# A change to a kernel

A Trainium2 kernel in Tile for eight cores. Each change is traced through the code before it is run; then its result is given, and at the end why.

## The inputs

From the reference program:

~~~python
kernel_name = 'mk_decoder_preln_d1_seqx_r4_e5970c'
~~~

The reference program's inputs, by name, type and shape, before any split over the cores:

~~~text
x: bfloat16 [4, 512, 512]
ctx_1024: bfloat16 [4, 512, 256]
L0_attn_Wqkv: bfloat16 [512, 6144]
L0_attn_Wz: bfloat16 [512, 2048]
L0_attn_Wb: bfloat16 [512, 16]
L0_attn_Wa: bfloat16 [512, 16]
L0_attn_conv_w: bfloat16 [6144, 1, 4]
L0_attn_A_log: bfloat16 [16]
L0_attn_dt_bias: bfloat16 [16]
L0_attn_norm_w: bfloat16 [128]
L0_attn_Wout: bfloat16 [2048, 512]
L0_xattn_Wq: bfloat16 [128, 256]
L0_xattn_bq: bfloat16 [128]
L0_xattn_Wk: bfloat16 [128, 256]
L0_xattn_bk: bfloat16 [128]
L0_ffn_A: bfloat16 [8, 64, 512]
L0_ffn_Bw: bfloat16 [8, 512, 64]
L0_ffn_Wg: bfloat16 [8, 512]
~~~

## The kernel

This version passes the check below.

~~~python
import numpy as np
import concourse.bass as bass
import concourse.tile as tile
from concourse import mybir
BF = mybir.dt.bfloat16
F32 = mybir.dt.float32
ACT = mybir.ActivationFunctionType
ALU = mybir.AluOpType
AX = mybir.AxisListType
NH = 8
NC = 4
NG = 4
P = 128
EPS6 = 1e-6
BATCH = ("core_a", "core_b")
LEVELS = [2, 4, 8, 16, 32, 64]
def input_shard_spec():
    return {
        "x": (BATCH, None, None),
        "ctx_1024": (BATCH, None, None),
        "L0_attn_Wz": (None, "hbm"),
        "L0_attn_Wb": (None, "hbm"),
        "L0_attn_Wa": (None, "hbm"),
        "L0_attn_A_log": ("hbm",),
        "L0_attn_dt_bias": ("hbm",),
        "L0_attn_Wout": ("hbm", None),
    }
def _consts():
    i = np.arange(P)
    ident = np.eye(P, dtype=np.float32)
    swap = np.zeros((P, P), np.float32)
    swap[i, (i + 64) % P] = 1.0
    upper = (i[:, None] <= i[None, :]).astype(np.float32)
    slower = (i[:, None] > i[None, :]).astype(np.float32)
    neg = np.where(i[:, None] <= i[None, :], 0.0, -30000.0).astype(np.float32)
    base = np.concatenate([ident, upper, slower, neg], axis=1)
    perm = np.stack([ident, swap])
    lm = []
    for s in [1] + LEVELS:
        bi = i[:, None] // s
        bt = i[None, :] // s
        lm.append(((bt % 2 == 1) & (bi == bt - 1)).astype(np.float32))
    ie = []
    for s in LEVELS:
        cols = i[(i // s) % 2 == 0]
        ie.append(ident[:, cols])
    return base, perm, np.concatenate(lm, axis=1), np.concatenate(ie, axis=1)
def kernel(tc: tile.TileContext, ins: dict, outs: list) -> None:
    nc = tc.nc
    ins = {k: v[tuple(slice(None) for _ in v.shape)] for k, v in ins.items()}
    x = ins["x"]
    ctx = ins["ctx_1024"]
    wqkv = ins["L0_attn_Wqkv"]
    out = outs[0][:, :, :]
    GROUPS = [list(range(8))]
    base_np, perm_np, lm_np, ie_np = _consts()
    import ml_dtypes
    bf = ml_dtypes.bfloat16
    base_d = nc.inline_tensor(base_np.astype(bf), name="c_base")
    perm_d = nc.inline_tensor(perm_np.astype(bf), name="c_perm")
    lm_d = nc.inline_tensor(lm_np.astype(bf), name="c_lm")
    ie_d = nc.inline_tensor(ie_np.astype(bf), name="c_ie")
    pid_s = nc.sync.partition_id()
    half_s = nc.sync.snap(pid_s % 2)
    pid_v = nc.vector.partition_id()
    partner_v = nc.vector.snap(((pid_v + 1) % 2) + (pid_v // 2) * 2)
    pools = []
    def pool(name, bufs, **kw):
        p = tc.tile_pool(name=name, bufs=bufs, **kw)
        r = p.__enter__()
        pools.append(p)
        return r
    cp = pool("const", 1)
    wp = pool("wts", 1)
    wk = pool("work", 2)
    sm = pool("small", 2)
    ps = pool("psum", 1, space=bass.MemoryType.PSUM)
    def psbig():
        return ps.tile([P, 512], F32, name="big", tag="big", bufs=3)
    def psinv():
        return ps.tile([P, 512], F32, name="inv", tag="inv", bufs=3)
    def pschain():
        return ps.tile([P, 512], F32, name="chain", tag="chain", bufs=2)
    def pstr():
        return ps.tile([P, 1024], BF, name="trp", tag="big", bufs=3)[:, 0:512]
    xt = cp.tile([P, NC, 512], BF, name="xt", tag="t4", bufs=3)
    xv = x[0].rearrange("(c p) d -> p c d", p=P)
    nc.sync.dma_start(out=xt[:, 0:2], in_=xv[:, 0:2])
    base = cp.tile([P, 4 * P], BF, name="base")
    nc.scalar.dma_start(out=base[:], in_=base_d[:, :])
    nc.sync.dma_start(out=xt[:, 2:4], in_=xv[:, 2:4])
    ident = base[:, 0:P]
    upper = base[:, P:2 * P]
    slower = base[:, 2 * P:3 * P]
    neg = base[:, 3 * P:4 * P]
    xwq = wk.tile([P, 2, 256], BF, name="xwq", tag="raw", bufs=8)
    nc.gpsimd.dma_start(out=xwq[:, 0, :], in_=ins["L0_xattn_Wq"])
    nc.gpsimd.dma_start(out=xwq[:, 1, :], in_=ins["L0_xattn_Wk"])
    ctxt = cp.tile([P, 4, 256], BF, name="ctxt", tag="t4", bufs=3)
    nc.gpsimd.dma_start(out=ctxt[:], in_=ctx[0].rearrange("(n p) c -> p n c", p=P))
    hp = cp.tile([P, 2, 8], BF, name="hp")
    nc.scalar.dma_start(out=hp[:, 0, :], in_=ins["L0_attn_A_log"].unsqueeze(0).broadcast_to([P, 8]))
    nc.scalar.dma_start(out=hp[:, 1, :], in_=ins["L0_attn_dt_bias"].unsqueeze(0).broadcast_to([P, 8]))
    wab = cp.tile([P, 4, 16], BF, name="wab")
    nc.scalar.dma_start(out=wab[:, :, 0:8], in_=ins["L0_attn_Wb"].rearrange("(k p) h -> p k h", p=P))
    nc.scalar.dma_start(out=wab[:, :, 8:16], in_=ins["L0_attn_Wa"].rearrange("(k p) h -> p k h", p=P))
    xb = cp.tile([P, 2], BF, name="xb")
    nc.scalar.dma_start(out=xb[:, 0:1], in_=ins["L0_xattn_bq"].unsqueeze(1))
    nc.scalar.dma_start(out=xb[:, 1:2], in_=ins["L0_xattn_bk"].unsqueeze(1))
    cw = wk.tile([24, P, 4], BF, name="cw", tag="raw", bufs=8)
    convw = ins["L0_attn_conv_w"].rearrange("(g e h p) o k -> g e h p (o k)", g=3, e=2, p=P)
    w3 = wqkv.rearrange("(k p) (g e c) -> p k g e c", p=P, g=3, e=2)
    wts = []
    def load_w(g):
        wt = wp.tile([P, 3, 4, 256], BF, name="wt", bufs=4)
        wts.append(wt)
        for q in (1, 2, 0):
            nc.sync.dma_start(
                out=wt[:, q],
                in_=w3[:, :, q, bass.ds(half_s, 1), g * 256:(g + 1) * 256].rearrange("p k e c -> p k (e c)"),
            )
            if g == 0:
                nc.sync.dma_start(
                    out=cw[q * 8:(q + 1) * 8],
                    in_=convw[q, bass.ds(half_s, 1)].rearrange("e h p k -> (e h) p k"),
                )
    load_w(0)
    lm = cp.tile([P, 7, P], BF, name="lm")
    nc.sync.dma_start(out=lm[:], in_=lm_d[:, :].rearrange("p (l f) -> p l f", l=7))
    ie = cp.tile([P, 6, 64], BF, name="ie")
    nc.sync.dma_start(out=ie[:], in_=ie_d[:, :].rearrange("p (l f) -> p l f", l=6))
    load_w(1)
    wz = cp.tile([P, 4, 1024], BF, name="wz", tag="b8", bufs=3)
    wzv = ins["L0_attn_Wz"].rearrange("(k p) c -> p k c", p=P)
    nc.sync.dma_start(out=wz[:, :, 0:512], in_=wzv[:, :, 0:512])
    perm = cp.tile([P, P], BF, name="perm")
    nc.sync.dma_start(out=perm[:], in_=perm_d[bass.ds(half_s, 1)].rearrange("e p f -> (e p) f"))
    load_w(2)
    load_w(3)
    nc.sync.dma_start(out=wz[:, :, 512:1024], in_=wzv[:, :, 512:1024])
    wo = cp.tile([P, NH, 512], BF, name="wo")
    nc.sync.dma_start(out=wo[:], in_=ins["L0_attn_Wout"].rearrange("(h p) d -> p h d", p=P))
    nw = cp.tile([P, 1], BF, name="nw")
    nc.sync.dma_start(out=nw[:], in_=ins["L0_attn_norm_w"].unsqueeze(1))
    wg = cp.tile([8, 512], BF, name="wg")
    nc.sync.dma_start(out=wg[:], in_=ins["L0_ffn_Wg"])
    xm = cp.tile([P, 2, 512], BF, name="xm")
    xh = x[0].rearrange("(r j e p) d -> r j p e d", r=2, j=2, e=2)
    for r in range(2):
        for j in range(2):
            nc.sync.dma_start(
                out=xm[j * 64:(j + 1) * 64, r],
                in_=xh[r, j, :, bass.ds(half_s, 1), :].rearrange("p e d -> p (e d)"),
            )
    fst = cp.tile([P, 2, 4, 512], BF, name="fst", tag="rx", bufs=2)
    fa = fst[:, 0]
    fb = fst[:, 1].rearrange("p m (e r) -> p m e r", e=8)
    nc.sync.dma_start(out=fa, in_=ins["L0_ffn_A"].rearrange("e r d -> (e r) d").rearrange("(m p) d -> p m d", p=P))
    for m in range(4):
        nc.sync.dma_start(out=fb[:, m], in_=ins["L0_ffn_Bw"][:, m * P:(m + 1) * P, :].rearrange("e o r -> o e r"))
    ones = cp.tile([P, P], BF, name="ones")
    nc.vector.memset(ones[:], 1.0)
    half_c = cp.tile([P, 8], F32, name="half_c")
    nc.vector.memset(half_c[:, 0:4], -0.5)
    nc.vector.memset(half_c[:, 4:8], 0.5)
    zt = [cp.tile([P, NC, P], BF, name="zt%d" % l) for l in range(6)]
    lo = [cp.tile([P, NC, P], BF, name="lo%d" % l) for l in range(6)]
    def presets():
        for l in range(6):
            nc.vector.memset(lo[l][:], 0.0)
            nc.vector.tensor_copy(out=zt[l][:], in_=ident.unsqueeze(1).broadcast_to([P, NC, P]))
    def layernorm(src, dst):
        st = sm.tile([P, 6], F32, name="lnst")
        mv = sm.tile([P, 2], F32, name="lnmv")
        rs = sm.tile([P, 1], F32, name="lnrs")
        nc.vector.bn_stats(out=st[:], in_=src)
        nc.vector.bn_aggr(out=mv[:], in_=st[:])
        nc.vector.tensor_scalar(out=rs[:], in0=mv[:, 1:2], scalar1=1e-5, scalar2=None, op0=ALU.add)
        nc.gpsimd.tensor_tensor(out=rs[:], in0=rs[:], in1=half_c[:, 0:1], op=ALU.pow)
        nc.vector.tensor_scalar(out=dst, in0=src, scalar1=mv[:, 0:1], scalar2=rs[:], op0=ALU.subtract, op1=ALU.mult)
    z0 = cp.tile([P, 1], F32, name="z0")
    eA = cp.tile([P, 8], F32, name="eA")
    nc.scalar.activation(out=eA[:], in_=hp[:, 0], func=ACT.Exp)
    warm = cp.tile([P, 8], F32, name="warm")
    nc.scalar.activation(out=warm[:], in_=eA[:], func=ACT.Softplus)
    xnT = cp.tile([P, 4, 512], BF, name="xnT")
    xn = cp.tile([P, NC, 512], BF, name="xn", tag="t4", bufs=3)
    lst = sm.tile([P, NC, 6], F32, name="lst", bufs=1)
    lmv = sm.tile([P, NC, 2], F32, name="lmv", bufs=1)
    lrs = sm.tile([P, NC], F32, name="lrs", bufs=1)
    for b in range(2):
        for c in (2 * b, 2 * b + 1):
            nc.vector.bn_stats(out=lst[:, c], in_=xt[:, c])
            nc.vector.bn_aggr(out=lmv[:, c], in_=lst[:, c])
        nc.vector.tensor_scalar(out=lrs[:, 2 * b:2 * b + 2], in0=lmv[:, 2 * b:2 * b + 2, 1], scalar1=1e-5, scalar2=None, op0=ALU.add)
        nc.gpsimd.tensor_tensor(out=lrs[:, 2 * b:2 * b + 2], in0=lrs[:, 2 * b:2 * b + 2], in1=half_c[:, 0:2], op=ALU.pow)
        for c in (2 * b, 2 * b + 1):
            nc.vector.tensor_scalar(out=xn[:, c], in0=xt[:, c], scalar1=lmv[:, c, 0:1], scalar2=lrs[:, c:c + 1], op0=ALU.subtract, op1=ALU.mult)
    for k in range(4):
        t = pstr()
        for c in range(NC):
            nc.tensor.transpose(t[:, c * P:(c + 1) * P], xn[:, c, k * P:(k + 1) * P], ident)
        if k % 2:
            nc.scalar.copy(out=xnT[:, k], in_=t[:])
        else:
            nc.vector.tensor_copy(out=xnT[:, k], in_=t[:])
    ctxT = [wk.tile([P, 512], BF, name="ctxT", tag="raw", bufs=8) for _ in range(2)]
    for cc in range(2):
        t = ps.tile([P, 1024], BF, name="trx", tag="chain", bufs=2)[:, 0:512]
        for n in range(4):
            nc.tensor.transpose(t[:, n * P:(n + 1) * P], ctxt[:, n, cc * P:(cc + 1) * P], ident)
        nc.scalar.copy(out=ctxT[cc][:], in_=t[:])
    xwT = wk.tile([P, 2, 2, P], BF, name="xwT", tag="raw", bufs=8)
    t = ps.tile([P, 1024], BF, name="trx", tag="chain", bufs=2)[:, 0:512]
    for w in range(2):
        for cc in range(2):
            nc.tensor.transpose(t[:, (w * 2 + cc) * P:(w * 2 + cc + 1) * P], xwq[:, w, cc * P:(cc + 1) * P], ident)
    nc.scalar.copy(out=xwT[:].rearrange("p a b f -> p (a b f)"), in_=t[:])
    xqk = cp.tile([P, 2, 512], BF, name="xqk", tag="t4", bufs=3)
    xbf = cp.tile([P, 2], F32, name="xbf")
    nc.vector.tensor_copy(out=xbf[:], in_=xb[:])
    for w in range(2):
        pp = pschain()
        for cc in range(2):
            nc.tensor.matmul(pp[:], lhsT=xwT[:, w, cc], rhs=ctxT[cc][:], start=(cc == 0), stop=(cc == 1))
        nc.scalar.activation(out=xqk[:, w], in_=pp[:], func=ACT.Identity, bias=xbf[:, w:w + 1])
    gp = psbig()
    for c in range(NC):
        for k in range(4):
            nc.tensor.matmul(gp[:, c * 16:(c + 1) * 16], lhsT=xnT[:, k, c * P:(c + 1) * P], rhs=wab[:, k], start=(k == 0), stop=(k == 3))
    gp3 = gp[:, 0:64].rearrange("p (c h) -> p c h", c=NC)
    sarg = cp.tile([P, NC, 16], F32, name="sarg")
    nc.vector.tensor_scalar(out=sarg[:, :, 0:8], in0=gp3[:, :, 0:8], scalar1=-1.0, scalar2=None, op0=ALU.mult)
    nc.vector.tensor_tensor(out=sarg[:, :, 8:16], in0=gp3[:, :, 8:16], in1=hp[:, 1].unsqueeze(1).broadcast_to([P, NC, 8]), op=ALU.add)
    sp = cp.tile([P, NC, 16], F32, name="sp")
    nc.scalar.activation(out=sp[:], in_=sarg[:], func=ACT.Softplus)
    beta = cp.tile([P, NH, NC], F32, name="beta")
    nc.scalar.activation(out=beta[:], in_=sp[:, :, 0:8].rearrange("p c h -> p h c"), func=ACT.Exp, scale=-1.0)
    nc.vector.tensor_scalar(out=z0[:], in0=beta[:, 0, 0:1], scalar1=2.0, scalar2=None, op0=ALU.is_gt)
    gneg = cp.tile([P, NH, NC], F32, name="gneg")
    nc.vector.tensor_tensor(out=gneg[:], in0=sp[:, :, 8:16].rearrange("p c h -> p h c"), in1=eA[:].unsqueeze(2).broadcast_to([P, NH, NC]), op=ALU.mult)
    gb = cp.tile([P, 32], BF, name="gb")
    nc.vector.tensor_scalar(out=gb[:], in0=gneg[:].rearrange("p h c -> p (h c)"), scalar1=-1.0, scalar2=None, op0=ALU.mult)
    gcol = psbig()
    nc.tensor.matmul(gcol[:, 0:32], lhsT=upper, rhs=gb[:], start=True, stop=True)
    nc.tensor.matmul(gcol[:, 32:64], lhsT=ones[:], rhs=gb[:], start=True, stop=True)
    nc.tensor.matmul(gcol[:, 64:96], lhsT=slower, rhs=gb[:], start=True, stop=True)
    gex = cp.tile([P, 96], F32, name="gex")
    nc.scalar.activation(out=gex[:], in_=gcol[:, 0:96], func=ACT.Exp)
    ngam = cp.tile([P, 32], F32, name="ngam")
    nc.vector.tensor_scalar(out=ngam[:], in0=gex[:, 0:32], scalar1=-1.0, scalar2=None, op0=ALU.mult)
    gC = gex[:, 32:64]
    eC = gex[:, 64:96]
    ET = cp.tile([P, NH, NC, P], BF, name="ET", tag="b8", bufs=3)
    GB = cp.tile([P, NH, NC, P], BF, name="GB", tag="b8", bufs=3)
    zb = cp.tile([P, 1], F32, name="zb")
    def decay(h):
        bt = wk.tile([P, NC, P], BF, name="bt", tag="raw", bufs=8)
        nc.vector.tensor_tensor(
            out=bt[:], in0=upper.unsqueeze(1).broadcast_to([P, NC, P]),
            in1=gb[:, h * 4:(h + 1) * 4].unsqueeze(2).broadcast_to([P, NC, P]), op=ALU.mult)
        btf = bt[:].rearrange("p c t -> p (c t)")
        e1 = psinv()
        nc.tensor.matmul(e1[:], lhsT=slower, rhs=btf, start=True, stop=False)
        nc.tensor.matmul(e1[:], lhsT=ident, rhs=neg.unsqueeze(1).broadcast_to([P, NC, P]), start=False, stop=True)
        nc.scalar.activation(out=ET[:, h].rearrange("p c t -> p (c t)"), in_=e1[:], func=ACT.Exp)
        e2 = psinv()
        nc.tensor.matmul(e2[:], lhsT=ones[:], rhs=btf, start=True, stop=True)
        nc.scalar.activation(out=GB[:, h].rearrange("p c t -> p (c t)"), in_=e2[:], func=ACT.Exp)
        if h == NH - 1:
            nc.vector.tensor_scalar(out=zb[:], in0=GB[:, h, 0, 0:1], scalar1=2.0, scalar2=None, op0=ALU.is_gt)
    attT = cp.tile([P, 4, 512], BF, name="attT")
    def softmax_part():
        att = cp.tile([P, 4, 512], BF, name="att", tag="t4", bufs=3)
        for m in range(4):
            pp = pschain()
            nc.tensor.matmul(pp[:], lhsT=xqk[:, 0, m * P:(m + 1) * P], rhs=xqk[:, 1], start=True, stop=True)
            mx = sm.tile([P, 1], F32, name="xmx")
            nc.vector.reduce_max(out=mx[:], in_=pp[:], axis=AX.X)
            nc.vector.tensor_scalar(out=mx[:], in0=mx[:], scalar1=-1.0, scalar2=z0[:], op0=ALU.mult, op1=ALU.add)
            ssum = sm.tile([P, 1], F32, name="xsum")
            ee = wk.tile([P, 512], BF, name="xee", tag="raw", bufs=8)
            nc.scalar.activation(out=ee[:], in_=pp[:], func=ACT.Exp, bias=mx[:], accum_out=ssum[:])
            rr = sm.tile([P, 1], F32, name="xrr")
            nc.vector.reciprocal(out=rr[:], in_=ssum[:])
            nc.vector.tensor_scalar(out=att[:, m], in0=ee[:], scalar1=rr[:], scalar2=None, op0=ALU.mult)
            yield 1.5
        for n in range(4):
            t = ps.tile([P, 1024], BF, name="trx", tag="chain", bufs=2)[:, 0:512]
            for m in range(4):
                nc.tensor.transpose(t[:, m * P:(m + 1) * P], att[:, m, n * P:(n + 1) * P], ident)
            nc.vector.tensor_copy(out=attT[:, n], in_=t[:])
            yield 3.0
    cwc = cp.tile([P, 24, 4], BF, name="cwc")
    def conv_cols():
        t = pstr()
        for k in range(4):
            nc.tensor.transpose(t[:, k * 24:(k + 1) * 24], cw[:, :, k], ident[0:24, 0:24])
        nc.vector.tensor_copy(out=cwc[:], in_=t[:, 0:96].rearrange("p (k t) -> p t k", k=4))
    def diags(g):
        dg = wp.tile([P, 3, 2, 4, P], BF, name="dg%d" % g)
        dgs[g] = dg
        for q in (1, 2, 0):
            for hh in range(2):
                ti = q * 8 + 2 * g + hh
                nc.gpsimd.tensor_tensor(
                    out=dg[:, q, hh], in0=ident.unsqueeze(1).broadcast_to([P, 4, P]),
                    in1=cwc[:, ti].unsqueeze(2).broadcast_to([P, 4, P]), op=ALU.mult)
                yield 1.2
    def ffn_weights():
        faT = cp.tile([P, 4, 512], BF, name="faT", tag="t4", bufs=3)
        fbT = cp.tile([P, 4, 512], BF, name="fbT", tag="t4", bufs=3)
        ffw.extend([faT, fbT])
        for k in range(4):
            t = pstr()
            for m in range(4):
                nc.tensor.transpose(t[:, m * P:(m + 1) * P], fa[:, m, k * P:(k + 1) * P], ident)
            nc.vector.tensor_copy(out=faT[:, k], in_=t[:])
            yield 3.0
        for k in range(4):
            t = pstr()
            for m in range(4):
                nc.tensor.transpose(t[:, m * P:(m + 1) * P], fb[:, m, 2 * k:2 * k + 2].rearrange("p e r -> p (e r)"), ident)
            nc.vector.tensor_copy(out=fbT[:, k], in_=t[:])
            yield 3.0
        wgT = cp.tile([P, 4, 8], BF, name="wgT")
        t = pstr()
        for k in range(4):
            nc.tensor.transpose(t[:, k * 8:(k + 1) * 8], wg[:, k * P:(k + 1) * P], ident[0:8, 0:8])
        nc.vector.tensor_copy(out=wgT[:].rearrange("p a b -> p (a b)"), in_=t[:, 0:32])
        ffw.append(wgT)
        yield 0.0
    KT, VS, KD, ATt, QG, TT, UU, MM, LTs, nsbs = {}, {}, {}, {}, {}, {}, {}, {}, {}, {}
    ZS = [cp.tile([P, 2, NH, P], BF, name="ZS%d" % i) for i in range(2)]
    oT = [cp.tile([P, NH, 2, 2, 64], BF, name="oT%d" % i) for i in range(2)]
    bcols, ermss = {}, {}
    tails = cp.tile([P, 4, 3, 2, 3], BF, name="tails")
    def project(u, q):
        r, g = u
        pp = psbig()
        for hh in range(2):
            for k in range(4):
                nc.tensor.matmul(pp[:, hh * 256:(hh + 1) * 256], lhsT=wts[g][:, q, k, hh * P:(hh + 1) * P], rhs=xnT[:, k, r * 256:(r + 1) * 256], start=(k == 0), stop=(k == 3))
        raw = wk.tile([P, 2, 260], BF, name="raw%d" % q, tag="raw", bufs=8)
        pv = pp[:].rearrange("p (h t) -> p h t", h=2)
        nc.scalar.copy(out=raw[:, :, 3:259], in_=pv)
        if r == 0:
            nc.vector.tensor_scalar(out=raw[:, :, 0:3], in0=pv[:, :, 0:3], scalar1=0.0, scalar2=None, op0=ALU.mult)
            nc.vector.tensor_copy(out=tails[:, g, q], in_=pv[:, :, 253:256])
        else:
            nc.vector.scalar_tensor_tensor(out=raw[:, :, 0:3], in0=pv[:, :, 0:3], scalar=0.0, in1=tails[:, g, q], op0=ALU.mult, op1=ALU.add)
        return raw
    def conv(u, q, raw, dst):
        pp = psbig()
        for hh in range(2):
            for k in range(4):
                nc.tensor.matmul(pp[:, hh * 256:(hh + 1) * 256], lhsT=dgs[u[1]][:, q, hh, k], rhs=raw[:, hh, k:k + 256], start=(k == 0), stop=(k == 3))
        nc.scalar.activation(out=dst[:], in_=pp[:], func=ACT.Silu, bias=sbias(u))
    def sbias(u):
        return zb[:] if u in ((0, 0), (0, 1)) else 0.0
    def pick(ap, u):
        r, g = u
        return ap[:, 2 * g:2 * g + 2, 2 * r:2 * r + 2]
    def h4(ap):
        return ap.rearrange("p (h j t) -> p h j t", h=2, j=2)
    def kpath(u):
        r, g = u
        KT[u] = wk.tile([P, 512], BF, name="KT", bufs=4)
        TT[u] = wk.tile([P, NC, P], BF, name="TT", bufs=3)
        bcols[u] = bcol = sm.tile([P, NC], F32, name="bcol", bufs=4)
        raw = project(u, 1)
        yield 1.0
        conv(u, 1, raw, KT[u])
        yield 1.5
        sq = wk.tile([P, 512], BF, name="sqk", tag="sq", bufs=1)
        nc.vector.tensor_tensor(out=sq[:], in0=KT[u][:], in1=KT[u][:], op=ALU.mult)
        npz = psbig()
        kk = psbig()
        for c in range(NC):
            sl = slice(c * P, (c + 1) * P)
            nc.tensor.matmul(kk[:, sl], lhsT=KT[u][:, sl], rhs=KT[u][:, sl], start=True, stop=True)
        for c in range(NC):
            nc.tensor.matmul(npz[:, c:c + 1], lhsT=sq[:, c * P:(c + 1) * P], rhs=ones[:, 0:1], start=True, stop=True)
        nsbs[u] = nsb = sm.tile([P, 4], F32, name="nsb", bufs=4)
        nc.vector.tensor_scalar(out=nsb[:], in0=npz[:, 0:4], scalar1=EPS6, scalar2=None, op0=ALU.add)
        rki = sm.tile([P, 4], F32, name="rki")
        nc.vector.reciprocal(out=rki[:], in_=nsb[:])
        nc.vector.tensor_tensor(out=bcol[:].rearrange("p (h j) -> p h j", h=2), in0=pick(beta, u), in1=rki[:].rearrange("p (h j) -> p h j", h=2), op=ALU.mult)
        LT = wk.tile([P, NC, P], BF, name="LT", bufs=2)
        LTs[u] = LT
        for c in range(NC):
            nc.vector.scalar_tensor_tensor(out=LT[:, c], in0=kk[:, c * P:(c + 1) * P], scalar=bcol[:, c:c + 1], in1=ET[:, 2 * g + c // 2, 2 * r + c % 2], op0=ALU.mult, op1=ALU.mult)
        yield 1.0
    def qvpath(u):
        r, g = u
        QT = wk.tile([P, 512], BF, name="QT", bufs=2)
        QG[u] = wk.tile([P, 512], BF, name="QG", bufs=3)
        VS[u] = wk.tile([P, NC, P], BF, name="VS", bufs=3)
        KD[u] = wk.tile([P, NC, P], BF, name="KD", bufs=3)
        ATt[u] = wk.tile([P, NC, P], BF, name="ATt", bufs=3)
        ermss[u] = sm.tile([P, NC], F32, name="erms", bufs=4)
        raw2 = project(u, 2)
        yield 1.3
        kt = pstr()
        for c in range(NC):
            nc.tensor.transpose(kt[:, c * P:(c + 1) * P], KT[u][:, c * P:(c + 1) * P], ident)
        nc.vector.tensor_tensor(
            out=h4(KD[u][:].rearrange("p c t -> p (c t)")), in0=h4(kt),
            in1=pick(eC.rearrange("p (h c) -> p h c", h=NH), u).unsqueeze(3).broadcast_to([P, 2, 2, P]), op=ALU.mult)
        raw0 = project(u, 0)
        yield 1.3
        pp = psbig()
        for c in range(NC):
            hh, j = c // 2, c % 2
            for k in range(4):
                nc.tensor.matmul(pp[:, c * P:(c + 1) * P], lhsT=raw2[:, hh, j * P + k:j * P + k + P], rhs=dgs[g][:, 2, hh, k], start=(k == 0), stop=(k == 3))
        vt = wk.tile([P, NC, P], BF, name="vt", bufs=1)
        nc.scalar.activation(out=vt[:].rearrange("p c t -> p (c t)"), in_=pp[:], func=ACT.Silu, bias=sbias(u))
        inv = sm.tile([P, 4], F32, name="invk")
        nc.gpsimd.tensor_tensor(out=inv[:], in0=nsbs[u][:], in1=half_c[:, 4:8], op=ALU.pow)
        nc.gpsimd.tensor_tensor(out=VS[u][:], in0=vt[:], in1=inv[:].unsqueeze(2).broadcast_to([P, NC, P]), op=ALU.mult)
        yield 1.5
        conv(u, 0, raw0, QT)
        yield 2.0
        sq = wk.tile([P, 512], BF, name="sqq", tag="sq", bufs=1)
        nc.vector.tensor_tensor(out=sq[:], in0=QT[:], in1=QT[:], op=ALU.mult)
        nc.gpsimd.tensor_tensor(out=h4(QG[u][:]), in0=h4(QT[:]), in1=pick(GB, u), op=ALU.mult)
        kq = psbig()
        for c in range(NC):
            sl = slice(c * P, (c + 1) * P)
            nc.tensor.matmul(kq[:, sl], lhsT=KT[u][:, sl], rhs=QT[:, sl], start=True, stop=True)
        nc.vector.tensor_tensor(out=h4(ATt[u][:].rearrange("p c t -> p (c t)")), in0=h4(kq[:]), in1=pick(ET, u), op=ALU.mult)
        yield 1.0
        npz = psbig()
        for c in range(NC):
            nc.tensor.matmul(npz[:, c:c + 1], lhsT=sq[:, c * P:(c + 1) * P], rhs=ones[:, 0:1], start=True, stop=True)
        nc.vector.tensor_scalar(out=ermss[u][:], in0=npz[:, 0:4], scalar1=EPS6, scalar2=EPS6 * 128.0 * 128.0, op0=ALU.add, op1=ALU.mult)
        yield 0.5
    def inverse(h):
        LT, T8 = LTs[h], TT[h]
        tn = wk.tile([P, NC, P], BF, name="tn", bufs=2)
        tmp = wk.tile([P, NC, P], BF, name="tmpl", bufs=1)
        nc.vector.tensor_tensor(out=tmp[:], in0=LT[:], in1=lm[:, 0].unsqueeze(1).broadcast_to([P, NC, P]), op=ALU.mult)
        nc.vector.tensor_tensor(out=T8[:], in0=ident.unsqueeze(1).broadcast_to([P, NC, P]), in1=tmp[:], op=ALU.subtract)
        pt = pstr()
        for u in range(NC):
            nc.tensor.transpose(pt[:, u * P:(u + 1) * P], T8[:, u], ident)
        nc.scalar.copy(out=tn[:].rearrange("p u t -> p (u t)"), in_=pt[:])
        yield 1.2
        for l, s in enumerate(LEVELS):
            nb = P // (2 * s)
            def cols(ap, odd):
                return ap.rearrange("p (b two s) -> p b two s", two=2, s=s)[:, :, odd, :]
            def colsu(ap, odd):
                return ap.rearrange("p u (b two s) -> p (u b) two s", two=2, s=s)[:, :, odd, :]
            def split(ap, odd):
                return ap.rearrange("p u (b two s) -> p u b two s", two=2, s=s)[:, :, :, odd, :]
            L, Z = lo[l], zt[l]
            eng = nc.vector
            eng.tensor_tensor(
                out=split(L[:], 1), in0=split(LT[:], 1),
                in1=cols(lm[:, l + 1], 1).unsqueeze(1).broadcast_to([P, NC, nb, s]), op=ALU.mult)
            zp = psinv()
            for u in range(NC):
                nc.tensor.matmul(zp[:, u * 64:(u + 1) * 64], lhsT=L[:, u], rhs=cols(tn[:, u], 0), start=True, stop=True)
            nc.vector.tensor_tensor(
                out=split(Z[:], 0),
                in0=ie[:, l].rearrange("p (b s) -> p b s", s=s).unsqueeze(1).broadcast_to([P, NC, nb, s]),
                in1=zp[:, 0:256].rearrange("p (u b s) -> p u b s", u=NC, s=s), op=ALU.subtract)
            yield 1.0
            p12 = psinv()
            if s < 64:
                for u in range(NC):
                    nc.tensor.matmul(p12[:, u * 64:(u + 1) * 64], lhsT=T8[:, u], rhs=cols(Z[:, u], 0), start=True, stop=True)
            for u in range(NC):
                nc.tensor.matmul(p12[:, 256 + u * 64:256 + (u + 1) * 64], lhsT=Z[:, u], rhs=cols(T8[:, u], 1), start=True, stop=True)
            if s < 64:
                nc.scalar.copy(out=colsu(tn[:], 0), in_=p12[:, 0:256].rearrange("p (b s) -> p b s", s=s))
            nc.scalar.copy(out=colsu(T8[:], 1), in_=p12[:, 256:512].rearrange("p (b s) -> p b s", s=s))
            yield 1.0
    def zproj(r):
        for j in range(2):
            c = 2 * r + j
            for hb in range(2):
                pp = psbig()
                for k in range(4):
                    nc.tensor.matmul(pp[:], lhsT=xnT[:, k, c * P:(c + 1) * P], rhs=wz[:, k, hb * 512:(hb + 1) * 512], start=(k == 0), stop=(k == 3))
                nc.scalar.activation(out=ZS[r][:, j, hb * 4:hb * 4 + 4].rearrange("p h v -> p (h v)"), in_=pp[:], func=ACT.Silu, bias=sbias((r, 0)))
                yield 3.0
    Mc = [cp.tile([P, P], BF, name="Mc%d" % h) for h in range(NH)]
    def chain(u, hh):
        r, g = u
        h = 2 * g + hh
        cb = pschain()
        for j in range(2):
            c = 2 * r + j
            i = hh * 2 + j
            sl = slice(i * P, (i + 1) * P)
            if c == 0:
                R = VS[u][:, i]
            else:
                nc.tensor.matmul(cb[:, 0:P], lhsT=KT[u][:, sl], rhs=MM[h, c][:], start=True, stop=True)
                Rt = wk.tile([P, P], BF, name="Rt", bufs=4)
                nc.vector.scalar_tensor_tensor(out=Rt[:], in0=cb[:, 0:P], scalar=ngam[:, h * 4 + c:h * 4 + c + 1], in1=VS[u][:, i], op0=ALU.mult, op1=ALU.add)
                R = Rt[:]
                yield 0.9
            nc.tensor.matmul(cb[:, P:2 * P], lhsT=TT[u][:, i], rhs=R, start=True, stop=True)
            U = wk.tile([P, P], BF, name="U", bufs=8)
            nc.scalar.activation(out=U[:], in_=cb[:, P:2 * P], func=ACT.Copy, scale=bcols[u][:, i:i + 1])
            UU[h, c] = U
            yield 0.9
            if c < NC - 1:
                nc.tensor.matmul(cb[:, 2 * P:3 * P], lhsT=KD[u][:, i], rhs=U[:], start=True, stop=True)
                Mn = Mc[h] if c == 1 else wk.tile([P, P], BF, name="M", bufs=6)
                if c == 0:
                    nc.vector.tensor_copy(out=Mn[:], in_=cb[:, 2 * P:3 * P])
                else:
                    nc.vector.scalar_tensor_tensor(out=Mn[:], in0=MM[h, c][:], scalar=gC[:, h * 4 + c:h * 4 + c + 1], in1=cb[:, 2 * P:3 * P], op0=ALU.mult, op1=ALU.add)
                MM[h, c + 1] = Mn
            yield 0.9
    def outp(u):
        r, g = u
        op = psbig()
        for i in range(NC):
            h, c = 2 * g + i // 2, 2 * r + i % 2
            o = op[:, i * P:(i + 1) * P]
            nc.tensor.matmul(o, lhsT=ATt[u][:, i], rhs=UU[h, c][:], start=True, stop=(c == 0))
            if c > 0:
                nc.tensor.matmul(o, lhsT=QG[u][:, i * P:(i + 1) * P], rhs=MM[h, c][:], start=False, stop=True)
        ssq = sm.tile([P, 4], F32, name="ssq")
        junk = wk.tile([P, P], BF, name="junk", bufs=1)
        for i in range(NC):
            nc.scalar.activation(out=junk[:], in_=op[:, i * P:(i + 1) * P], func=ACT.Square, accum_out=ssq[:, i:i + 1])
        ob = wk.tile([P, NC, P], BF, name="ob", bufs=2)
        nc.vector.tensor_tensor(
            out=h4(ob[:].rearrange("p c t -> p (c t)")), in0=h4(op[:]),
            in1=ZS[r][:, :, 2 * g:2 * g + 2].rearrange("p j h v -> p h j v"), op=ALU.mult)
        rr = sm.tile([P, 4], F32, name="rr")
        nc.vector.tensor_tensor(out=rr[:], in0=ssq[:], in1=ermss[u][:], op=ALU.add)
        nc.gpsimd.tensor_tensor(out=rr[:], in0=rr[:], in1=half_c[:, 0:4], op=ALU.pow)
        permr = wk.tile([P, NC, P], BF, name="permr", bufs=1)
        nc.gpsimd.tensor_tensor(
            out=permr[:], in0=perm[:].unsqueeze(1).broadcast_to([P, NC, P]),
            in1=rr[:].unsqueeze(2).broadcast_to([P, NC, P]), op=ALU.mult)
        yield 6.0
        ot = psbig()
        for i in range(NC):
            nc.tensor.matmul(ot[:, i * P:(i + 1) * P], lhsT=ob[:, i], rhs=permr[:, i], start=True, stop=True)
        for hh in range(2):
            nc.scalar.activation(out=oT[r][:, 2 * g + hh], in_=ot[:, hh * 256:(hh + 1) * 256].rearrange("p (j m f) -> p m j f", j=2, m=2), func=ACT.Copy, scale=nwf[:])
    chp, dgs = {}, {}
    ffw = []
    nwf = cp.tile([P, 1], F32, name="nwf")
    nc.vector.tensor_scalar(out=nwf[:], in0=nw[:], scalar1=float(128.0 ** 0.5), scalar2=None, op0=ALU.mult)
    class Merge:
        def __init__(self):
            self.items = []
        def add(self, t, gen):
            self.items.append([t, len(self.items), gen])
        def run(self):
            while self.items:
                it = min(self.items, key=lambda v: (v[0], v[1]))
                try:
                    it[0] += next(it[2])
                except StopIteration:
                    self.items.remove(it)
    def decays():
        for h in range(NH):
            decay(h)
            yield 1.0
    T = 14.0
    conv_cols()
    presets()
    mg = Merge()
    mg.add(-6.0, decays())
    mg.add(-9.0, softmax_part())
    for i in range(8):
        u = (i // 4, i % 4)
        t0 = i * T
        if i < 4:
            mg.add(t0 - 8.0, diags(i))
        mg.add(t0, kpath(u))
        mg.add(t0 + 6.5, inverse(u))
        mg.add(t0 + 3.0, qvpath(u))
        for hh in range(2):
            mg.add(t0 + 22.0 + 0.4 * hh, chain(u, hh))
        mg.add(t0 + 29.0, outp(u))
    mg.add(T, zproj(0))
    mg.add(4 * T, zproj(1))
    mg.add(1.5 * T, ffn_weights())
    recv, every = {}, {}
    def transpose4(src, name):
        t = pstr()
        for k in range(4):
            nc.tensor.transpose(t[:, k * P:(k + 1) * P], src[:, k * P:(k + 1) * P], ident)
        d = wk.tile([P, 4, P], BF, name=name, tag="raw", bufs=8)
        nc.scalar.copy(out=d[:].rearrange("p k t -> p (k t)"), in_=t[:])
        return d
    def center(src, dst):
        st = sm.tile([P, 6], F32, name="lnst")
        mv = sm.tile([P, 2], F32, name="lnmv")
        rs = sm.tile([P, 1], F32, name="lnrs")
        nc.vector.bn_stats(out=st[:], in_=src)
        nc.vector.bn_aggr(out=mv[:], in_=st[:])
        nc.vector.tensor_scalar(out=rs[:], in0=mv[:, 1:2], scalar1=1e-5, scalar2=None, op0=ALU.add)
        nc.vector.tensor_scalar(out=dst, in0=src, scalar1=mv[:, 0:1], scalar2=None, op0=ALU.subtract)
        nc.gpsimd.tensor_tensor(out=rs[:], in0=rs[:], in1=half_c[:, 0:1], op=ALU.pow)
        return rs
    def post(r):
        faT, fbT, wgT = ffw
        recv[r] = cp.tile([P, 8, 512], BF, name="recv%d" % r, tag="rx", bufs=2)
        pt, pm = psinv(), psinv()
        for h in range(NH):
            if h == NH - 2:
                yield 8.0
            nc.tensor.matmul(pt[:], lhsT=oT[r][:, h, 1].rearrange("p j f -> p (j f)"), rhs=wo[:, h], start=(h == 0), stop=(h == NH - 1))
            if h < NH - 2:
                nc.tensor.matmul(pm[:], lhsT=oT[r][:, h, 0].rearrange("p j f -> p (j f)"), rhs=wo[:, h], start=(h == 0), stop=False)
        snd = wk.tile([P, 512], BF, name="snd", tag="raw", bufs=8)
        nc.scalar.copy(out=snd[:], in_=pt[:])
        with tc.collective(replica_groups=GROUPS, shared_outs=[recv[r][:]], sems=1) as cc:
            (sem,) = cc.sems
            inc = cc.remote_dma_broadcast_einops(recv[r][:], snd[:], remote_sem=sem, repeat="R p f -> S p R f")
            cc.wait_inc(sem, inc, acquire=[recv[r][:]])
        for h in (NH - 2, NH - 1):
            nc.tensor.matmul(pm[:], lhsT=oT[r][:, h, 0].rearrange("p j f -> p (j f)"), rhs=wo[:, h], start=False, stop=(h == NH - 1))
        x12 = cp.tile([P, 2, 512], F32, name="x12", tag="x12")
        x1, x2 = x12[:, 0], x12[:, 1]
        nc.vector.tensor_tensor(out=x1, in0=pm[:], in1=xm[:, r], op=ALU.add)
        yield 6.0
        nc.vector.tensor_tensor(out=x1, in0=x1, in1=recv[r][:, bass.ds(partner_v, 1), :].rearrange("p e d -> p (e d)"), op=ALU.add)
        xl = wk.tile([P, 512], BF, name="xl", tag="raw", bufs=8)
        rs1 = center(x1, xl[:])
        yield 3.0
        xlT = transpose4(xl, "xlT")
        yield 2.0
        pp = psbig()
        for n in range(4):
            nc.tensor.matmul(pp[:], lhsT=xlT[:, n], rhs=attT[:, n], start=(n == 0), stop=(n == 3))
        nc.vector.scalar_tensor_tensor(out=x2, in0=pp[:], scalar=rs1[:], in1=x1, op0=ALU.mult, op1=ALU.add)
        xf = wk.tile([P, 512], BF, name="xf", tag="raw", bufs=8)
        rs2 = center(x2, xf[:])
        yield 4.0
        xfT = transpose4(xf, "xfT")
        yield 2.0
        lg = pschain()
        for k in range(4):
            nc.tensor.matmul(lg[:, 0:8], lhsT=xfT[:, k], rhs=wgT[:, k], start=(k == 0), stop=(k == 3))
        hpz = psbig()
        for k in range(4):
            nc.tensor.matmul(hpz[:], lhsT=xfT[:, k], rhs=faT[:, k], start=(k == 0), stop=(k == 3))
        mx = sm.tile([P, 1], F32, name="fmx")
        nc.vector.reduce_max(out=mx[:], in_=lg[:, 0:8], axis=AX.X)
        dl = sm.tile([P, 8], F32, name="fdl")
        nc.vector.tensor_scalar(out=dl[:], in0=lg[:, 0:8], scalar1=mx[:], scalar2=rs2[:], op0=ALU.subtract, op1=ALU.mult)
        th = sm.tile([P, 8], F32, name="fth")
        nc.scalar.activation(out=th[:], in_=dl[:], func=ACT.Tanh, scale=0.5)
        hit = sm.tile([P, 8], F32, name="fhit")
        nc.vector.tensor_scalar(out=hit[:], in0=dl[:], scalar1=0.0, scalar2=None, op0=ALU.is_ge)
        cum = sm.tile([P, 8], F32, name="fcum")
        nc.vector.tensor_tensor_scan(out=cum[:], data0=hit[:], data1=hit[:], initial=0.0, op0=ALU.add, op1=ALU.bypass)
        nc.vector.tensor_scalar(out=cum[:], in0=cum[:], scalar1=1.0, scalar2=4.0, op0=ALU.is_le, op1=ALU.mult)
        nc.vector.scalar_tensor_tensor(out=hit[:], in0=hit[:], scalar=rs2[:], in1=cum[:], op0=ALU.mult, op1=ALU.mult)
        den = sm.tile([P, 8], F32, name="fden")
        nc.vector.tensor_scalar(out=den[:], in0=th[:], scalar1=-1.0, scalar2=1.0, op0=ALU.mult, op1=ALU.add)
        nc.vector.reciprocal(out=den[:], in_=den[:])
        ex = sm.tile([P, 8], F32, name="fex")
        nc.vector.scalar_tensor_tensor(out=ex[:], in0=th[:], scalar=1.0, in1=den[:], op0=ALU.add, op1=ALU.mult)
        es = sm.tile([P, 1], F32, name="fes")
        nc.vector.reduce_sum(out=es[:], in_=ex[:], axis=AX.X)
        nc.vector.reciprocal(out=es[:], in_=es[:])
        nc.vector.tensor_scalar(out=hit[:], in0=hit[:], scalar1=es[:], scalar2=None, op0=ALU.mult)
        hm = wk.tile([P, 512], BF, name="hm", tag="raw", bufs=8)
        nc.vector.tensor_tensor(out=hm[:].rearrange("p (e r) -> p e r", e=8), in0=hpz[:].rearrange("p (e r) -> p e r", e=8), in1=hit[:].unsqueeze(2).broadcast_to([P, 8, 64]), op=ALU.mult)
        yield 5.0
        hT = transpose4(hm, "hT")
        yield 2.0
        every[r] = cp.tile([P, 8, 512], BF, name="every%d" % r, tag="rx", bufs=2)
        ov = out.rearrange("b (r j e p) d -> r j e p b d", r=2, j=2, e=2)
        yp = psbig()
        for k in range(4):
            nc.tensor.matmul(yp[:], lhsT=hT[:, k], rhs=fbT[:, k], start=(k == 0), stop=(k == 3))
        x3 = wk.tile([P, 512], BF, name="x3", tag="raw", bufs=8)
        nc.vector.tensor_tensor(out=x3[:], in0=yp[:], in1=x2, op=ALU.add)
        with tc.collective(replica_groups=GROUPS, shared_outs=[every[r][:]], sems=1) as cc:
            (sem,) = cc.sems
            inc = cc.remote_dma_broadcast_einops(every[r][:], x3[:], remote_sem=sem, repeat="R p f -> S p R f")
            cc.wait_inc(sem, inc, acquire=[every[r][:]])
        for j in range(2):
            for e in range(2):
                eng = nc.sync if e == 0 else nc.scalar
                eng.dma_start(
                    out=ov[r, j, e],
                    in_=every[r][j * 64:(j + 1) * 64].rearrange("p (b e) d -> p b e d", e=2)[:, :, e, :])
        yield 0.0
    mg.add(3 * T + 30.0, post(0))
    mg.add(7 * T + 28.0, post(1))
    mg.run()
    for p in reversed(pools):
        p.__exit__(None, None, None)
~~~

## The check

Each version is built for the chip and then run in the instruction-level simulator with its race detector on. The run must end, and the outputs must be finite and agree with the reference within bounds. A version can fail by a data race, a semaphore race, a deadlock, NaN or inf, wrong values, a read of memory that it has not written, or a refusal by the build. The simulator fills memory that was never written with NaN and refuses most reads of bytes that still belong to an earlier tile. Tile gives a tile its slot at its first write; tiles of one tag take their slots in the order in which the code first writes them, while other ready work may be reordered; a deadlock over slots is found when the kernel is built.

## Change 1, to the kernel above

~~~diff
--- before.py
+++ after.py
@@ -568,7 +568,7 @@
         for h in range(NH):
             decay(h)
             yield 1.0
-    T = 14.0
+    T, TK = 14.0, 13.0
     conv_cols()
     presets()
     mg = Merge()
@@ -576,18 +576,18 @@
     mg.add(-9.0, softmax_part())
     for i in range(8):
         u = (i // 4, i % 4)
-        t0 = i * T
+        t0, tk = i * T, i * TK
         if i < 4:
-            mg.add(t0 - 8.0, diags(i))
-        mg.add(t0, kpath(u))
-        mg.add(t0 + 6.5, inverse(u))
+            mg.add(tk - 8.0, diags(i))
+        mg.add(tk, kpath(u))
+        mg.add(tk + 6.5, inverse(u))
         mg.add(t0 + 3.0, qvpath(u))
         for hh in range(2):
-            mg.add(t0 + 22.0 + 0.4 * hh, chain(u, hh))
-        mg.add(t0 + 29.0, outp(u))
+            mg.add(tk + 22.0 + 0.4 * hh, chain(u, hh))
+        mg.add(max(t0, tk) + 29.0, outp(u))
     mg.add(T, zproj(0))
-    mg.add(4 * T, zproj(1))
-    mg.add(1.5 * T, ffn_weights())
+    mg.add(4 * T + 16.0, zproj(1))
+    mg.add(2 * T, ffn_weights())
     recv, every = {}, {}
     def transpose4(src, name):
         t = pstr()
@@ -609,9 +609,9 @@
     def post(r):
         faT, fbT, wgT = ffw
         recv[r] = cp.tile([P, 8, 512], BF, name="recv%d" % r, tag="rx", bufs=2)
-        pt, pm = psinv(), psinv()
+        pt, pm = (psbig(), psbig()) if r == 0 else (psinv(), psinv())
         for h in range(NH):
-            if h == NH - 2:
+            if h == NH - 2 and r == 1:
                 yield 8.0
             nc.tensor.matmul(pt[:], lhsT=oT[r][:, h, 1].rearrange("p j f -> p (j f)"), rhs=wo[:, h], start=(h == 0), stop=(h == NH - 1))
             if h < NH - 2:
@@ -693,8 +693,8 @@
                     out=ov[r, j, e],
                     in_=every[r][j * 64:(j + 1) * 64].rearrange("p (b e) d -> p b e d", e=2)[:, :, e, :])
         yield 0.0
-    mg.add(3 * T + 30.0, post(0))
-    mg.add(7 * T + 28.0, post(1))
+    mg.add(7 * TK + 9.0, post(0))
+    mg.add(7 * TK + 28.0, post(1))
     mg.run()
     for p in reversed(pools):
         p.__exit__(None, None, None)
~~~

### Trace

1. Diff by hunk.
 - `T, TK = 14.0, 13.0`: a second period; it touches only code order, which `Merge.run` sets by time and then index.
 - Loop: `diags`, `kpath`, `inverse` and `chain` move to period 13; `qvpath` stays at `t0 + 3.0`; `outp` goes to `max(t0, tk) + 29.0`. Tags affected include KT, LT, TT, bcol, nsb, U, M, `raw`, `sq` and PSUM `big`/`inv`/`chain`.
 - `zproj(1)` 56 to 72; `ffn_weights` 21 to 28.
 - `post`: `pt, pm` come from `big` for r=0, and the `yield 8.0` stays only for r=1.
 - `post(0)` 72 to 100; `post(1)` 126 to 119.

2. Does `kpath` find what it reads? `diags(i)` starts at 13i-8 and writes q=1 at 13i-8 and 13i-6.8; `conv` in `kpath(i)` is at 13i+1. `decays` writes `zb` at -6+7 = 1.0, tied with the first `conv` at 1.0; `decays` was added first, so its index wins. ET for all heads is written by 1.0, before the LT product at 2.5. These reads are covered.

3. Does `chain` still follow its producers? `chain(i)` starts at 13i+22. T8 is last written at 13i+6.5+1.2+5·2+1 = 13i+18.7. VS is written at 14i+5.6, which for i=7 is 103.6 against 113. U is complete by about 13i+27, and `outp(i)` starts at 14i+29. For i=7 that is about 118 against 127.

4. Rings with long lives. LT (bufs=2): last read 13i+17.7, slot wanted again at 13i+28.5. TT (3): last read near 13i+27, rewritten at 13i+45.5. U (8 slots, 4 per unit): `outp(i)` reads at 14i+29, unit i+2 writes from about 13i+48; for i=5 that is 99 against 113. KT (4): rewritten at 13i+53, after its last readers (for i=3: chain near 66, rewrite at 92). Each ring has room.

5. The one-slot tag that `kpath` and `qvpath` share, `sq`. `kpath` has `sq = wk.tile(... name="sqk", tag="sq", bufs=1)`, written and read by `npz` inside its third segment, at 13j+2.5. `qvpath` has `name="sqq", tag="sq", bufs=1`; its segments start at 14i+3, +4.3, +5.6, +7.1, +9.1 and +10.1. `sqq` is written at 14i+9.1, and `yield 1.0` stands before `nc.tensor.matmul(npz..., lhsT=sq...)` at 14i+10.1. Can a `sqk` write fall between these?
 - Old code: 14j+2.5 against 14i+9.1 to 14i+10.1; the difference would have to be a multiple of 14 between 6.6 and 7.6, so never.
 - First trips now: `qvpath(0)` 9.1 to 10.1; `kpath` 2.5 and 15.5; clear.
 - Middle: `qvpath(3)` 51.1 to 52.1; `kpath(4)` 54.5; clear.
 - `qvpath(5)`: 79.1 to 80.1; `kpath(6)` 80.5; clear, by 0.4.
 - `qvpath(6)`: starts 87, then 88.3, 89.6, 91.1, 93.1 (writes `sqq`), 94.1 (reads it). `kpath(7)`: 91, 92, 93.5 (writes `sqk`). 93.5 lies between 93.1 and 94.1.

6. Can reordering free that slot? `sqk(7)` needs the only `sq` slot, released after the last reader of `sqq(6)`, the `npz` matmuls of 94.1. Those are the first writes of a `big` tile. The code writes `kpath(7)`'s `big` tiles earlier: `kk`, then `npz`, whose matmul reads `sqk(7)`. Tiles of one tag are first written in code order, so the q-side `npz` cannot take its slot before the k-side `npz`. The cycle is: `sqk` write waits for `sqq` release, which waits for the q-side `npz` matmul, which waits behind the k-side `npz`, which waits for the `sqk` write. Three `big` slots do not help, since the order blocks it. No schedule escapes, and the build finds it.

7. `post(0)` with `big`: `pt` and `pm` are both finished before `yield 6.0`, so two of three slots are held within one segment, with no other `big` tile between. oT[0] is complete at 71+6 = 77, before 100. The matmuls still write one bank each (512 fp32, 2 KiB), the limit the Trainium skill's PSUM page states. `ffw` is full by about 52.

8. `post(1)` against `outp`. `post(1)` starts at 119 and reads heads 0 to 5; `outp(6)` writes heads 4 and 5 of `oT[1]`... by pair index g=2 at 113+6 = 119, and its lower index wins the tie. After `yield 8.0`, `post(1)` is at 127 and reads heads 6 and 7. `outp(7)` starts at max(98, 91)+29 = 127 and writes those heads after `yield 6.0`, at 133. The old times were 134 against 133. So matmuls reading `oT[1][:, 6, 1]` are emitted before any write of those bytes: a second fault, a read of never-written memory, met only when the program runs.

9. Remaining places. `chain` tag: `lg` of `post(0)` at 117 follows `chain(7, 0)`, whose last `cb` use is at 116.6, so a slot is released. `x12` (one slot): r=0 last read at 124, r=1 first write at 127. `rx` order of first writes: fst, recv0, every0 (124), recv1 (127), every1 (151); two slots suffice. ZS[1] is complete at 81 and `outp(4)` reads it at 85.

10. Weighing. Two faults are certain. The unwritten read of `oT[1]` needs a built program to show itself; the cycle over the single `sq` slot and the order of `big` is expected to stop the build first. The forecast is a deadlock at scheduling, around `kpath(7)` and `qvpath(6)`.

Verdict before the run: it deadlocks (chance of passing: 2 in 100).

### Result

The version deadlocked.

~~~text
concourse.bass_interp.DeadlockException: Deadlock detected!
Tile sqk_2649 (needed by I-2650, InstTensorTensor from kernel.py::376) is waiting for a slot of tag 'sq' of pool 'work' (bufs=1); all of that tag's slots are held by sqq_2640.
If the tiles on a line above must be live at the same time, raise bufs= for their tag or give some of them another tag.
Core 0, ins I-2657, InstMatmult from kernel.py::383 deadlocked waiting for instruction I-2650, InstTensorTensor from kernel.py::376 to complete in instruction I-2657
Core 0, ins I-2658, InstMatmult from kernel.py::383 deadlocked waiting for instruction I-2650, InstTensorTensor from kernel.py::376 to complete in instruction I-2658
Core 0, ins I-2658, InstMatmult from kernel.py::383 deadlocked waiting for instruction I-2657, InstMatmult from kernel.py::383 to start in instruction I-2658
Core 0, ins I-2659, InstMatmult from kernel.py::383 deadlocked waiting for instruction I-2657, InstMatmult from kernel.py::383 to start in instruction I-2659
Core 0, ins I-2660, InstMatmult from kernel.py::383 deadlocked waiting for instruction I-2658, I
~~~

## Trying a fix

Steps 5 and 6 found it: `sqk_2649`, needed by I-2650 (line 376), waits for tag `sq`, bufs=1, held by `sqq_2640`; I-2657 at line 383 waits behind it. Writing `sqq` after the yield, beside its reader, closes it. Step 8's fault needs `post(1)` later.

~~~diff
--- before.py
+++ after.py
@@ -423,6 +423,4 @@
         conv(u, 0, raw0, QT)
         yield 2.0
-        sq = wk.tile([P, 512], BF, name="sqq", tag="sq", bufs=1)
-        nc.vector.tensor_tensor(out=sq[:], in0=QT[:], in1=QT[:], op=ALU.mult)
         nc.gpsimd.tensor_tensor(out=h4(QG[u][:]), in0=h4(QT[:]), in1=pick(GB, u), op=ALU.mult)
         kq = psbig()
@@ -432,4 +430,6 @@
         nc.vector.tensor_tensor(out=h4(ATt[u][:].rearrange("p c t -> p (c t)")), in0=h4(kq[:]), in1=pick(ET, u), op=ALU.mult)
         yield 1.0
+        sq = wk.tile([P, 512], BF, name="sqq", tag="sq", bufs=1)
+        nc.vector.tensor_tensor(out=sq[:], in0=QT[:], in1=QT[:], op=ALU.mult)
         npz = psbig()
         for c in range(NC):
@@ -695,5 +695,5 @@
         yield 0.0
     mg.add(7 * TK + 9.0, post(0))
-    mg.add(7 * TK + 28.0, post(1))
+    mg.add(7 * T + 28.0, post(1))
     mg.run()
     for p in reversed(pools):
~~~

Each `sq` tile is now written and last read within one segment, so no other can fall between. `QT` lives one segment longer, until 14i+10.1, well before its slot returns two units later. `post(1)` resumes at 134, after `outp(7)` writes heads 6 and 7 at 133. No space is added. The `inv` tiles held from 126 to 134 meet no `inverse`. The remaining risk is a liveness or collective fault hidden by the deadlock. Chance of passing: 91 in 100.

The patched version passed the check.

The run confirms that the deadlock is gone and that the outputs agree; it was not run on a chip. It tested the `sq` and `post(1)` hunks together, so neither is proven alone. The patch cures both faults for the check. It gives up the earlier start of `post(1)`, 126 again instead of 119. Another place was `yield 8.0`, lengthened to 15.0 with the start left at 119; that is untried.

## Why change 1 failed

The deadlock rests on the rule of slots. Tiles of one tag are first written in code order, as the check states, and with one slot the tag's next first write waits for the last reader of the tile before it. A last reader that stands later in the code is a deadlock only if it cannot be ordered ahead of that write. Here it could not, by the order of `big` in step 6. With both periods at 14, the starts of a `kpath` and of the `t0` of any `qvpath` differed by a multiple of 14, and the needed gap of 6.6 to 7.6 was never met.

The second fault, which the failed build never reached, rests on another rule: a read must follow its write in the code. Before the change `post(1)` resumed at 134, after `outp(7)` wrote at 133.

On a chip. The build stops while the instructions are being ordered, so no program exists and nothing reaches a chip.

The trace in hindsight. Steps 5 and 6 decided it: the sweep to the last pair, then the wait through `big`. The recount agrees: 93.1, 93.5, 94.1 for `sq`; 127 against 133 for `oT[1]`; 117 against 116.6 for `chain`; 124 against 127 for `x12`. The result settles the order of the two faults as far as the deadlock coming first. Step 6's link through the `big` tag is only partly shown, because the message is truncated; it rests on the rule of first writes in code order.

The second fault, in step 8, was not run.

To carry over. When two generators that share a one-slot tag get different periods, compute for every index pair whether one's first write falls between the other's write and a last read behind a `yield`. Where it does, ask whether that last read can still be ordered ahead of the waiting write; if it waits, through another tag's order or through data, for that write, the build deadlocks. Include the last pairs, where the drift is largest.
